# A change to a kernel

A Trainium2 kernel in Tile for eight cores. Each change is traced through the code before it is run; then its result is given, and at the end why.

## The inputs

From the reference program:

~~~python
kernel_name = 'mk_seq_postln_d1_jaxref_r4_b829c3'
~~~

The reference program's inputs, by name, type and shape, before any split over the cores:

~~~text
L0_attn_x: bfloat16 [8, 512, 256]
L0_attn_norm1_w: bfloat16 [256]
L0_attn_norm1_b: bfloat16 [256]
L0_attn_gate_w: bfloat16 [256, 512]
L0_attn_gate_b: bfloat16 [512]
L0_attn_state_w: bfloat16 [256, 256]
L0_attn_state_b: bfloat16 [256]
L0_attn_out_w: bfloat16 [256, 256]
L0_attn_out_b: bfloat16 [256]
L0_attn_norm2_w: bfloat16 [256]
L0_attn_norm2_b: bfloat16 [256]
L0_attn_mlp_w1: bfloat16 [256, 1024]
L0_attn_mlp_b1: bfloat16 [1024]
L0_attn_mlp_w2: bfloat16 [1024, 256]
L0_attn_mlp_b2: bfloat16 [256]
L0_ffn_ln_gamma: bfloat16 [256]
L0_ffn_ln_beta: bfloat16 [256]
L0_ffn_abel_w: bfloat16 [256, 256]
L0_ffn_abel_b: bfloat16 [256]
L0_ffn_moe_gate_w: bfloat16 [256, 8]
L0_ffn_moe_gate_b: bfloat16 [8]
L0_ffn_ew1: bfloat16 [8, 256, 512]
L0_ffn_eb1: bfloat16 [8, 512]
L0_ffn_ew2: bfloat16 [8, 512, 256]
L0_ffn_eb2: bfloat16 [8, 256]
L0_ffn_gens: bfloat16 [3, 256, 256]
L0_ffn_gc_w: bfloat16 [512, 1]
L0_ffn_gc_b: bfloat16 [1]
~~~

## The kernel

This version passes the check below.

~~~python
import math
from contextlib import ExitStack
import concourse.bass as bass
from concourse import mybir
from concourse.kernels.custom_comms.mesh import tile_mesh_allgather_device
from concourse.masks import make_identity
F32 = mybir.dt.float32
F32R = mybir.dt.float32r
BF = mybir.dt.bfloat16
I32 = mybir.dt.int32
ACT = mybir.ActivationFunctionType
OP = mybir.AluOpType
AX = mybir.AxisListType
EPS = 1e-5
NWARM = 15
CHUNKS = ((0,), (1, 2), (3,))
GROUPS = [list(range(8))]
def input_shard_spec():
    return {"L0_attn_x": (("core_a", "core_b", "hbm"), None, None)}
def run(*streams):
    live = [[g, n] for g, n in streams]
    while live:
        for s in list(live):
            for _ in range(s[1]):
                try:
                    next(s[0])
                except StopIteration:
                    live.remove(s)
                    break
def kernel(tc, ins, outs):
    nc = tc.nc
    I = {k.replace("L0_", ""): v for k, v in ins.items()}
    out = outs[0]
    V, S, G, T = nc.vector, nc.scalar, nc.gpsimd, nc.tensor
    with ExitStack() as st:
        const = st.enter_context(tc.sbuf_pool(name="const", bufs=1))
        work = st.enter_context(tc.sbuf_pool(name="work", bufs=2))
        psA = st.enter_context(tc.psum_pool(name="psA", bufs=3))
        psU = st.enter_context(tc.psum_pool(name="psU", bufs=3))
        psX = st.enter_context(tc.psum_pool(name="psX", bufs=1))
        psC = st.enter_context(tc.psum_pool(name="psC", bufs=1))
        def ct(name, shape, dt=F32):
            return const.tile(shape, dt, name=name, tag=name)
        def wt(name, shape, dt=F32, bufs=None, tag=None):
            return work.tile(shape, dt, name=name, tag=tag or name, bufs=bufs)
        def bank(pool, dt=F32, shape=(128, 2, 256)):
            tag = {id(psA): "A", id(psU): "U", id(psX): "X", id(psC): "C"}[id(pool)]
            return pool.tile(list(shape), dt, name="bank" + tag, tag=tag)
        xb = ct("xb", [128, 4, 256], BF)
        xsrc = I["attn_x"][0].rearrange("(t p) d -> p t d", p=128)
        nc.sync.dma_start(out=xb[:, 0:2, :], in_=xsrc[:, 0:2, :])
        nc.sync.dma_start(out=xb[:, 2:4, :], in_=xsrc[:, 2:4, :])
        sw_b = ct("sw_b", [128, 2, 256], BF)
        S.dma_start(out=sw_b[:], in_=I["attn_state_w"].rearrange("(k p) n -> p k n", p=128))
        cols = {}
        def vec_rows(name, keys, eng):
            t = ct(name, [64, 128], BF)
            r = 0
            for key, n in keys:
                src = I[key]
                src = src.rearrange("e (m p) -> (e m) p", p=128) if len(src.shape) == 2 else src.rearrange("(m p) -> m p", p=128)
                eng.dma_start(out=t[r:r + n, :], in_=src)
                cols[key] = (name, r)
                r += n
            return t, r
        vE, nE = vec_rows("vrowE", (("attn_norm1_w", 2), ("attn_norm1_b", 2), ("attn_gate_b", 4), ("attn_state_b", 2)), nc.sync)
        def wr(key, k, n):
            t = ct("w_" + key, [128, k, n], F32R)
            G.dma_start(out=t[:], in_=I[key].rearrange("(k p) n -> p k n", p=128))
            return t
        def wb(src, name, k, n, eng=nc.sync):
            t = ct("w_" + name, [128, k, n], BF)
            eng.dma_start(out=t[:], in_=src.rearrange("(k p) n -> p k n", p=128))
            return t
        gw_b = wb(I["attn_gate_w"], "gate_b16", 2, 512, S)
        idb = ct("idb", [128, 128], BF)
        make_identity(nc, idb[:])
        idf = ct("idf", [128, 128], F32)
        make_identity(nc, idf[:])
        state_w = ct("w_attn_state_w", [128, 2, 256], F32R)
        gate_w = ct("w_attn_gate_w", [128, 2, 512], F32R)
        out_w = ct("w_attn_out_w", [128, 2, 256], F32R)
        G.tensor_copy(gate_w[:, 0, :], gw_b[:, 0, :])
        G.tensor_copy(gate_w[:, 1, :], gw_b[:, 1, :])
        G.tensor_copy(state_w[:], sw_b[:])
        pid = nc.sync.partition_id()
        gi = nc.sync.snap(pid % 3)
        gh = nc.sync.snap((pid // 3) % 2)
        gen = ct("gen", [128, 2, 256], BF)
        for k in range(2):
            r0 = gh * 128 if k == 0 else 128 - gh * 128
            for q in range(2):
                c0 = gh * 128 if q == 0 else 128 - gh * 128
                nc.sync.dma_start(out=gen[:, k, q * 128:(q + 1) * 128],
                                  in_=I["ffn_gens"][bass.ds(gi, 1), bass.ds(r0, 128), bass.ds(c0, 128)].rearrange("o p n -> p (o n)"))
        ow_b = wb(I["attn_out_w"], "out_b16", 2, 256)
        G.tensor_copy(out_w[:], ow_b[:])
        brow = ct("brow", [2, 256], BF)
        nc.sync.dma_start(out=brow[0:1, :], in_=I["attn_out_b"].rearrange("(o n) -> o n", o=1))
        nc.sync.dma_start(out=brow[1:2, :], in_=I["attn_mlp_b2"].rearrange("(o n) -> o n", o=1))
        mlp_w1 = wb(I["attn_mlp_w1"], "mlp1", 2, 1024)
        vL, nL = vec_rows("vrowL", (("attn_norm2_w", 2), ("attn_norm2_b", 2), ("attn_mlp_b1", 8), ("ffn_ln_gamma", 2),
                                    ("ffn_ln_beta", 2), ("ffn_eb1", 32)), nc.sync)
        mlp_w2 = wb(I["attn_mlp_w2"], "mlp2", 8, 256)
        ew1 = ct("ew1", [128, 8, 2, 512], BF)
        ew2 = ct("ew2", [128, 8, 4, 256], BF)
        def ld_e1(e):
            nc.sync.dma_start(out=ew1[:, e:e + 2].rearrange("p e k n -> p (e k) n"), in_=I["ffn_ew1"][e:e + 2].rearrange("e (k p) n -> p (e k) n", p=128))
        def ld_e2(e):
            nc.sync.dma_start(out=ew2[:, e:e + 2].rearrange("p e k n -> p (e k) n"), in_=I["ffn_ew2"][e:e + 2].rearrange("e (k p) n -> p (e k) n", p=128))
        mg_b = wb(I["ffn_moe_gate_w"], "mg_b16", 2, 8)
        moe_gw = ct("moe_gw", [128, 2, 8], F32R)
        G.tensor_copy(moe_gw[:], mg_b[:])
        abel_w = wb(I["ffn_abel_w"], "abel", 2, 256)
        arow = ct("arow", [1, 264], BF)
        nc.sync.dma_start(out=arow[:, 256:264], in_=I["ffn_moe_gate_b"].rearrange("(o n) -> o n", o=1))
        nc.sync.dma_start(out=arow[:, 0:256], in_=I["ffn_abel_b"].rearrange("(o n) -> o n", o=1))
        ld_e1(0)
        eb2 = ct("eb2", [8, 256], BF)
        nc.sync.dma_start(out=eb2[:], in_=I["ffn_eb2"][:, :])
        gcw = ct("gcw", [128, 512], BF)
        nc.sync.dma_start(out=gcw[:], in_=I["ffn_gc_w"].rearrange("a b -> (a b)").rearrange("(o n) -> o n", o=1).to_broadcast([128, 512]))
        gcb = ct("gcb", [128, 1], BF)
        nc.sync.dma_start(out=gcb[:], in_=I["ffn_gc_b"].rearrange("(o n) -> o n", o=1).to_broadcast([128, 1]))
        ld_e2(0)
        for e in (2, 4, 6):
            ld_e1(e)
            ld_e2(e)
        ones = ct("ones", [2, 128], BF)
        V.memset(ones[:], 1.0)
        warm = ct("warm", [128, 1], F32)
        V.memset(warm[:], 0.0)
        epst = ct("epst", [128, 1], F32)
        V.memset(epst[:], EPS)
        def table(name, after):
            ld = S.preload_act_table_set(name)
            for a in after:
                tc.add_manual_dep(ld.ins, a.ins.name, mybir.DependencyInfo(mybir.DependencyClass.NoSync, mybir.DependencyReason.DATA), reason="table order")
            return ld
        def behind(inst, ld):
            tc.add_manual_dep(inst.ins, ld.ins.name, mybir.DependencyInfo(mybir.DependencyClass.NoSync, mybir.DependencyReason.DATA), reason="table order")
        ld0 = table("natural_log_exp_and_others", [])
        mhalf = ct("mhalf", [128, 4], F32)
        G.memset(mhalf[:], -0.5)
        om = ct("om", [128, 128], F32)
        V.memset(om[:], 1.0)
        wz = ct("wz", [128, 256], BF)
        V.memset(wz[:], 0.0)
        iota = ct("iota", [128, 8], F32)
        G.iota(iota[:], pattern=[[1, 8]], base=0, channel_multiplier=0, allow_small_or_imprecise_dtypes=True)
        vecs = {}
        def make_vec(name, rows, n):
            p = bank(psA, BF, (128, 64))
            T.transpose(p[:, :n], rows[:n, :], idb[:n, :n])
            v = ct("v" + name, [128, n], F32)
            V.tensor_copy(v[:], p[:, :n])
            vecs[name] = v
        def col(key, m, n=1):
            name, r = cols[key]
            return vecs[name][:, r + m:r + m + n]
        tab = [ld0]
        ldg = []
        def stats(mv, j, src, tag):
            bs = wt("bs" + tag, [128, 6], bufs=4)
            V.bn_stats(bs[:], src)
            V.bn_aggr(mv[:, j, :], bs[:])
        def rstd_of(mv, n, tag, act=False):
            rs = wt("rs" + tag, [128, n])
            if act:
                behind(S.activation(rs[:], mv[:, :, 1], ACT.Ln, bias=epst[:]), tab[-1])
                last = S.activation(rs[:], rs[:], ACT.Exp, scale=-0.5)
                if tag == "2":
                    ldg.append(table("gelu_and_others", [last]))
            else:
                V.tensor_scalar(rs[:], mv[:, :, 1], EPS, None, op0=OP.add)
                G.tensor_tensor(rs[:], rs[:], mhalf[:, 0:n], op=OP.pow)
            return rs
        def negmul(mv, rs, j, tag):
            t = wt("nm" + tag, [128, 1], bufs=4)
            V.scalar_tensor_tensor(t[:], mv[:, j, 0:1], -1.0, rs, op0=OP.mult, op1=OP.mult)
            return t
        ybuf = ct("ybuf", [128, 2, 512], F32R)
        def front():
            wp = bank(psC, shape=(128, 256))
            for _ in range(NWARM):
                T.matmul(wp[:], lhsT=wz[:, 0:128], rhs=wz[:], start=True, stop=True)
            xtp = bank(psA, BF, (128, 2, 512))
            for t in range(4):
                for f in range(2):
                    T.transpose(xtp[:, f, t * 128:(t + 1) * 128], xb[:, t, f * 128:(f + 1) * 128], idb[:])
            mv = wt("mv1", [128, 4, 2])
            for t in range(4):
                stats(mv, t, xb[:, t, :], "1")
            rs = rstd_of(mv, 4, "1", act=True)
            xT = wt("xT", [128, 2, 512], BF, bufs=1)
            for f in range(2):
                S.copy(xT[:, f, :], xtp[:, f, :])
            make_vec("vrowE", vE, nE)
            wneg = wt("wneg", [128, 2])
            jw = wt("jw", [128, 256], BF, bufs=1)
            for k in range(2):
                S.activation(jw[:], sw_b[:, k, :], ACT.Copy, scale=-1.0 / 256, accum_out=wneg[:, k:k + 1])
            vv = wt("vv", [128, 2, 2])
            V.tensor_tensor(vv[:, :, 0], col("attn_norm1_w", 0, 2), wneg[:], op=OP.mult)
            vhl = wt("vhl", [128, 2, 2], BF)
            V.tensor_copy(vhl[:, :, 0], vv[:, :, 0])
            V.tensor_tensor(vhl[:, :, 1], vv[:, :, 0], vhl[:, :, 0], op=OP.subtract)
            bw = wt("bw", [128, 2])
            V.tensor_tensor(bw[:], col("attn_norm1_b", 0, 2), wneg[:], op=OP.mult)
            V.scalar_tensor_tensor(vv[:, :, 1], col("attn_state_b", 0, 2), 1.0 / 256, bw[:], op0=OP.mult, op1=OP.subtract)
            scp = bank(psU, shape=(128, 2))
            for k in range(2):
                T.matmul(scp[:], lhsT=om[:], rhs=vv[:, k, :], start=k == 0, stop=k == 1)
            sc = wt("sc", [128, 2])
            V.tensor_copy(sc[:], scp[:])
            zrp = bank(psU, shape=(128, 4, 2))
            for t in range(4):
                for k in range(2):
                    T.matmul(zrp[:, t, :], lhsT=xT[:, k, t * 128:(t + 1) * 128], rhs=vhl[:, k, :], start=k == 0, stop=k == 1)
            zr = wt("zr", [128, 4])
            V.tensor_reduce(zr[:], zrp[:], axis=AX.X, op=OP.add)
            V.scalar_tensor_tensor(zr[:], mv[:, :, 0], sc[:, 0:1], zr[:], op0=OP.mult, op1=OP.subtract)
            V.tensor_tensor(zr[:], zr[:], rs[:], op=OP.mult)
            zc = wt("zc", [128, 4])
            V.tensor_scalar(zc[:], zr[:], sc[:, 1:2], 40.0, op0=OP.add, op1=OP.min)
            behind(S.activation(zc[:], zc[:], ACT.Exp), ld0)
            S.activation(zc[:], zc[:], ACT.Ln, bias=1.0)
            dd = wt("dd", [128, 2, 4])
            V.scalar_tensor_tensor(dd[:, 0, :], zr[:], sc[:, 1:2], zc[:], op0=OP.add, op1=OP.max)
            last = S.activation(dd[:, 1, :], dd[:, 0, :], ACT.Exp, scale=-1.0)
            lds = table("silu_and_others", [last])
            xn = wt("xn", [128, 4, 256], bufs=1)
            for t in range(4):
                if t != 1:
                    V.tensor_scalar(xn[:, t, :], xb[:, t, :], mv[:, t, 0:1], rs[:, t:t + 1], op0=OP.subtract, op1=OP.mult)
                else:
                    nm = negmul(mv, rs[:, t:t + 1], t, "1")
                    S.activation(xn[:, t, :], xb[:, t, :], ACT.Identity, bias=nm[:], scale=rs[:, t:t + 1])
            tps = [bank(psA, shape=(128, 512)) for _ in range(2)]
            xnT = wt("xnT", [128, 2, 512], F32R, bufs=1)
            for h in range(2):
                sl = slice(h * 256, h * 256 + 256)
                for f in range(2):
                    for t in (2 * h, 2 * h + 1):
                        T.transpose(tps[f][:, t * 128:(t + 1) * 128], xn[:, t, f * 128:(f + 1) * 128], idf[:])
                S.activation(xnT[:, 0, sl], tps[0][:, sl], ACT.Identity, bias=col("attn_norm1_b", 0), scale=col("attn_norm1_w", 0))
                V.tensor_scalar(xnT[:, 1, sl], tps[1][:, sl], col("attn_norm1_w", 1), col("attn_norm1_b", 1), op0=OP.mult, op1=OP.add)
            dlb, dAb = bank(psX, shape=(128, 512)), bank(psC, shape=(128, 512))
            for q, p in enumerate((dlb, dAb)):
                for t in range(4):
                    T.matmul(p[:, t * 128:(t + 1) * 128], lhsT=dd[:, q, t:t + 1].to_broadcast([128, 128]), rhs=idf[:], start=True, stop=True)
            yield
            dls = wt("dls", [128, 512], bufs=1)
            S.copy(dls[:], dlb[:])
            silus = []
            gt = wt("gt", [128, 2, 512], bufs=1)
            gg = wt("gg", [128, 2, 512], F32R, bufs=1)
            for m in range(4):
                gp = bank(psU, shape=(128, 512))
                for k in range(2):
                    T.matmul(gp[:], lhsT=gate_w[:, k, m * 128:(m + 1) * 128], rhs=xnT[:, k, :], start=k == 0, stop=k == 1)
                silus.append(S.activation((gt if m < 2 else gg)[:, m % 2, :], gp[:], ACT.Silu, bias=col("attn_gate_b", m)))
                behind(silus[-1], lds)
            xg = wt("xg", [128, 2, 512], F32R, bufs=1)
            for m in range(2):
                V.tensor_tensor(xg[:, m, :], xnT[:, m, :].bitcast(F32), gt[:, m, :], op=OP.mult)
            yield
            ups, bps = [], []
            for dst, src in ((ups, xg), (bps, gg)):
                for m in range(2):
                    p = bank(psU if len(ups) + len(bps) < 3 else psA, shape=(128, 512))
                    for k in range(2):
                        T.matmul(p[:], lhsT=state_w[:, k, m * 128:(m + 1) * 128], rhs=src[:, k, :], start=k == 0, stop=k == 1)
                    dst.append(p)
            tab.append(table("natural_log_exp_and_others", silus))
            yield
            v = wt("v", [128, 2, 512], bufs=1, tag="xn")
            ud = wt("ud", [128, 2, 512], bufs=1, tag="gt")
            for c, tl in enumerate(CHUNKS):
                a, b = tl[0] * 128, tl[-1] * 128 + 128
                sl = slice(a, b)
                for m in range(2):
                    V.scalar_tensor_tensor(ud[:, m, sl], ups[m][:, sl], col("attn_state_b", m), dls[:, sl], op0=OP.add, op1=OP.mult)
                for m in range(2):
                    V.scalar_tensor_tensor(v[:, m, sl], bps[m][:, sl], col("attn_state_b", m), ud[:, m, sl], op0=OP.add, op1=OP.mult)
                    init = 0.0 if c == 0 else ybuf[:, m, a - 1:a].bitcast(F32)
                    V.tensor_tensor_scan(ybuf[:, m, sl], dAb[:, sl], v[:, m, sl], init, op0=OP.mult, op1=OP.add)
                if c == 0:
                    make_vec("vrowL", vL, nL)
                yield
        st_ = [dict() for _ in CHUNKS]
        def x1_into(p, t, last):
            T.matmul(p, lhsT=idb[:], rhs=xb[:, t, :], start=True, stop=False)
            if not last:
                T.matmul(p, lhsT=idb[:], rhs=xb[:, t, :], start=False, stop=False)
            r = 1 if last else 2
            T.matmul(p, lhsT=ones[0:r, :], rhs=brow[0:r, :], start=False, stop=False)
            for k in range(2):
                T.matmul(p, lhsT=ybuf[:, k, t * 128:(t + 1) * 128], rhs=out_w[:, k, :], start=False, stop=last and k == 1)
        def normalize(dst, src, mv, rs, j, tag):
            if j % 2 == 0:
                V.tensor_scalar(dst, src, mv[:, j, 0:1], rs, op0=OP.subtract, op1=OP.mult)
            else:
                nm = negmul(mv, rs, j, tag)
                S.activation(dst, src, ACT.Identity, bias=nm[:], scale=rs)
        def pre(c):
            d, tl = st_[c], CHUNKS[c]
            n = len(tl)
            N = n * 128
            x1 = bank(psA, shape=(128, n, 256))
            mv = wt("mv2", [128, n, 2])
            for j in range(n):
                x1_into(x1[:, j, :], tl[j], True)
                stats(mv, j, x1[:, j, :], "2")
            rs = rstd_of(mv, n, "2", act=c == 0)
            yield
            x2 = wt("x2", [128, n, 256], BF, bufs=1)
            for j in range(n):
                normalize(x2[:, j, :], x1[:, j, :], mv, rs[:, j:j + 1], j, "2")
            tp = bank(psA, BF, (128, 2, N))
            for f in range(2):
                for j in range(n):
                    T.transpose(tp[:, f, j * 128:(j + 1) * 128], x2[:, j, f * 128:(f + 1) * 128], idb[:])
            yield
            x2T = wt("x2T", [128, 2, N], BF)
            S.activation(x2T[:, 0, :], tp[:, 0, :], ACT.Identity, bias=col("attn_norm2_b", 0), scale=col("attn_norm2_w", 0))
            V.tensor_scalar(x2T[:, 1, :], tp[:, 1, :], col("attn_norm2_w", 1), col("attn_norm2_b", 1), op0=OP.mult, op1=OP.add)
            yield
            hT = wt("hT", [128, 8, N], BF, bufs=1)
            q = 4 // n
            for h in range(8 // q):
                hp = bank(psA, shape=(128, q, N))
                for mm in range(q):
                    m = q * h + mm
                    for k in range(2):
                        T.matmul(hp[:, mm, :], lhsT=mlp_w1[:, k, m * 128:(m + 1) * 128], rhs=x2T[:, k, :], start=k == 0, stop=k == 1)
                for mm in range(q):
                    m = q * h + mm
                    behind(S.activation(hT[:, m, :], hp[:, mm, :], ACT.Gelu, bias=col("attn_mlp_b1", m)), ldg[0])
                yield
            s = bank(psA, shape=(128, n, 256))
            mv = wt("mv3", [128, n, 2])
            for j in range(n):
                x1_into(s[:, j, :], tl[j], False)
                for k in range(8):
                    T.matmul(s[:, j, :], lhsT=hT[:, k, j * 128:(j + 1) * 128], rhs=mlp_w2[:, k, :], start=False, stop=k == 7)
                stats(mv, j, s[:, j, :], "3")
                yield
            rs = wt("rs3", [128, 2, n])
            V.tensor_scalar(rs[:, 0, :], mv[:, :, 1], 1.0 + EPS, EPS * EPS, op0=OP.mult, op1=OP.add)
            V.tensor_scalar(rs[:, 1, :], mv[:, :, 1], EPS, None, op0=OP.add)
            for i in range(2):
                G.tensor_tensor(rs[:, i, :], rs[:, i, :], mhalf[:, 0:n], op=OP.pow)
            xf = wt("xf", [128, n, 256], bufs=1)
            for j in range(n):
                normalize(xf[:, j, :], s[:, j, :], mv, rs[:, 0, j:j + 1], j, "3")
            yield
            tp = bank(psA, shape=(128, 2, N))
            for f in range(2):
                for j in range(n):
                    T.transpose(tp[:, f, j * 128:(j + 1) * 128], xf[:, j, f * 128:(f + 1) * 128], idf[:])
            yield
            xfT = wt("xfT", [128, 2, N], F32R, bufs=1)
            xfb = wt("xfb", [128, 2, N], BF)
            for f in range(2):
                V.tensor_scalar(xfb[:, f, :], tp[:, f, :], col("ffn_ln_gamma", f), col("ffn_ln_beta", f), op0=OP.mult, op1=OP.add)
                S.activation(xfT[:, f, :], tp[:, f, :], ACT.Identity, bias=col("ffn_ln_beta", f), scale=col("ffn_ln_gamma", f))
            d.update(xfb=xfb)
            yield
            lp = bank(psA, shape=(128, n, 8))
            for j in range(n):
                T.matmul(lp[:, j, :], lhsT=ones[0:1, :], rhs=arow[:, 256:264], start=True, stop=False)
                for k in range(2):
                    T.matmul(lp[:, j, :], lhsT=xfT[:, k, j * 128:(j + 1) * 128], rhs=moe_gw[:, k, :], start=False, stop=k == 1)
            lg = wt("lg", [128, n, 8])
            V.tensor_copy(lg[:], lp[:])
            m8 = wt("m8", [128, n, 8])
            i8 = wt("i8", [128, n, 8], mybir.dt.uint32)
            for j in range(n):
                V.max(m8[:, j, :], lg[:, j, :])
                V.max_index(i8[:, j, :], m8[:, j, :], lg[:, j, :])
            w12 = wt("w12", [128, n, 2])
            V.tensor_tensor(w12[:, :, 0], m8[:, :, 0], m8[:, :, 1], op=OP.subtract)
            V.tensor_tensor(w12[:, :, 1], m8[:, :, 1], m8[:, :, 0], op=OP.subtract)
            S.activation(w12[:], w12[:], ACT.Tanh, scale=0.5)
            fi = wt("fi", [128, n, 2])
            V.tensor_copy(fi[:], i8[:, :, 0:2])
            V.tensor_scalar(w12[:], w12[:], 0.5, 0.5, op0=OP.mult, op1=OP.add)
            W = wt("W", [128, n, 8], BF)
            wa = wt("wa", [128, n, 2, 8])
            for j in range(n):
                for q2 in range(2):
                    V.tensor_scalar(wa[:, j, q2, :], iota[:], fi[:, j, q2:q2 + 1], w12[:, j, q2:q2 + 1], op0=OP.is_equal, op1=OP.mult)
            V.tensor_tensor(W[:], wa[:, :, 0, :], wa[:, :, 1, :], op=OP.add)
            yield
            wbc = wt("wbc", [128, 8, N], BF)
            wT = bank(psA, BF, (8, N))
            for j in range(n):
                T.transpose(wT[:, j * 128:(j + 1) * 128], W[:, j, :], idb[:])
            WT = wt("WT", [8, N], BF)
            V.tensor_copy(WT[:], wT[:])
            d.update(wbc=wbc, WT=WT)
            for e0 in range(0, 8, q):
                wp = bank(psA, shape=(128, q, N))
                for ee in range(q):
                    for j in range(n):
                        T.matmul(wp[:, ee, j * 128:(j + 1) * 128], lhsT=W[:, j, e0 + ee:e0 + ee + 1].to_broadcast([128, 128]),
                                 rhs=idb[:], start=True, stop=True)
                if e0 // q % 2 == 0:
                    V.tensor_copy(wbc[:, e0:e0 + q, :], wp[:])
                else:
                    S.copy(wbc[:, e0:e0 + q, :], wp[:])
                yield
            rs2 = wt("rs2", [128, n])
            irs = wt("irs", [128, n])
            V.reciprocal(irs[:], rs[:, 0, :])
            V.scalar_tensor_tensor(rs2[:], rs[:, 1, :], 2.0, irs[:], op0=OP.mult, op1=OP.mult)
            ap_ = bank(psA, shape=(128, n, 256))
            for j in range(n):
                T.matmul(ap_[:, j, :], lhsT=ones[0:1, :], rhs=arow[:, 0:256], start=True, stop=False)
                for k in range(2):
                    T.matmul(ap_[:, j, :], lhsT=xfb[:, k, j * 128:(j + 1) * 128], rhs=abel_w[:, k, :], start=False, stop=k == 1)
            ab = wt("ab", [128, n, 256])
            S.activation(ab[:], ap_[:], ACT.Gelu)
            yield
            abg = wt("abg", [128, n])
            junk = wt("junk", [128, 256], bufs=1)
            for j in range(n):
                V.scalar_tensor_tensor(junk[:], ab[:, j, :], 0.5, gcw[:, 0:256], op0=OP.mult, op1=OP.mult, accum_out=abg[:, j:j + 1])
            gb2 = wt("gb2", [128, n])
            V.scalar_tensor_tensor(gb2[:], gcb[:].to_broadcast([128, n]), 0.5, abg[:], op0=OP.mult, op1=OP.add)
            base = wt("base", [128, n, 256])
            for j in range(n):
                V.scalar_tensor_tensor(base[:, j, :], xf[:, j, :], rs2[:, j:j + 1], ab[:, j, :], op0=OP.mult, op1=OP.add)
            d.update(ab=ab, gb2=gb2, base=base)
            yield
        def experts(c):
            d, n = st_[c], len(CHUNKS[c])
            N = n * 128
            q = 4 // n
            def l1(e):
                h = wt("h", [128, 4, N], BF, bufs=3)
                for g in range(4 // q):
                    up = bank(psU, shape=(128, q, N))
                    for mm in range(q):
                        m = q * g + mm
                        for k in range(2):
                            T.matmul(up[:, mm, :], lhsT=ew1[:, e, k, m * 128:(m + 1) * 128], rhs=d["xfb"][:, k, :], start=k == 0, stop=k == 1)
                    for mm in range(q):
                        m = q * g + mm
                        S.activation(h[:, m, :], up[:, mm, :], ACT.Gelu, bias=col("ffn_eb1", 4 * e + m))
                return h
            def scale(e, h):
                hs = wt("hs", [128, 4, N], BF, bufs=3)
                V.tensor_tensor(hs[:], h[:], d["wbc"][:, e, :].unsqueeze(1).to_broadcast([128, 4, N]), op=OP.mult)
                return hs
            h = l1(0)
            yield
            for e in range(8):
                hs = scale(e, h)
                if e < 7:
                    h = l1(e + 1)
                    yield
                if e == 0:
                    acc = bank(psC, shape=(128, 2, N))
                    d["acc"] = acc
                    for m in range(2):
                        T.matmul(acc[:, m, :], lhsT=eb2[:, m * 128:(m + 1) * 128], rhs=d["WT"][:], start=m == 0, stop=False, skip_group_check=True)
                for m in range(2):
                    for k in range(4):
                        T.matmul(acc[:, m, :], lhsT=ew2[:, e, k, m * 128:(m + 1) * 128], rhs=hs[:, k, :], start=False,
                                 stop=e == 7 and k == 3, skip_group_check=True)
                yield
        def esb(name, dt=F32R, bufs=1):
            return work.tile([128, 2, 256], dt, name=name, tag=name, bufs=bufs)
        flip = [0]
        def ebank():
            flip[0] ^= 1
            return bank(psX if flip[0] or flip[0:] == [2] else psC)
        def eprod(lT, rr, pool=None):
            p = bank(pool) if pool is not None else ebank()
            for m in range(2):
                for k in range(2):
                    T.matmul(p[:, m, :], lhsT=lT[:, k, m * 128:(m + 1) * 128], rhs=rr[:, k, :], start=k == 0, stop=k == 1)
            return p
        def etrans(src, dst, pool=None):
            p = bank(pool) if pool is not None else ebank()
            s32 = src[:].bitcast(F32)
            for a in range(2):
                for b in range(2):
                    T.transpose(p[:, a, b * 128:(b + 1) * 128], s32[:, b, a * 128:(a + 1) * 128], idf[:])
            S.copy(dst[:], p[:])
        every = ct("every", [128, 8, 256], F32)
        def expm_mine():
            NS = 4
            q = 2.0 ** -NS
            cf = [1.0 / math.factorial(k) for k in range(8)]
            A = esb("eA")
            G.tensor_copy(A[:], gen[:])
            AT = esb("eAT")
            p = bank(psX, BF, (128, 2, 256))
            for a in range(2):
                for b in range(2):
                    T.transpose(p[:, a, b * 128:(b + 1) * 128], gen[:, b, a * 128:(a + 1) * 128], idb[:])
            S.copy(AT[:], p[:])
            kI = ct("kI", [128, 8, 128], F32R)
            for k, c in enumerate(cf):
                G.tensor_scalar(kI[:, k, :], idf[:], c * q if k % 4 == 1 else c, None, op0=OP.mult)
            B2, B2T, B3, B4T = (esb(n) for n in ("eB2", "eB2T", "eB3", "eB4T"))
            S.mul(B2[:], eprod(AT, A)[:], q * q)
            S.mul(B2T[:], eprod(A, AT)[:], q * q)
            S.mul(B3[:], eprod(AT, B2)[:], q)
            V.tensor_copy(B4T[:], eprod(B2, B2T)[:])
            yield
            def poly(pm, m, k0, first):
                for i, src in ((1, A), (2, B2), (3, B3)):
                    T.matmul(pm, lhsT=kI[:, k0 + i, :], rhs=src[:, m, :], start=first and i == 1, stop=False, skip_group_check=True)
                T.matmul(pm[:, m * 128:(m + 1) * 128], lhsT=kI[:, k0, :], rhs=kI[:, 0, :], start=False, stop=True, skip_group_check=True)
            Tm = esb("eT")
            p = ebank()
            for m in range(2):
                poly(p[:, m, :], m, 4, True)
            V.tensor_copy(Tm[:], p[:])
            yield
            E = esb("eE", bufs=2)
            p = ebank()
            for m in range(2):
                for k in range(2):
                    T.matmul(p[:, m, :], lhsT=B4T[:, k, m * 128:(m + 1) * 128], rhs=Tm[:, k, :], start=k == 0, stop=False, skip_group_check=True)
                poly(p[:, m, :], m, 0, False)
            V.tensor_copy(E[:], p[:])
            ET = esb("eET", bufs=2)
            etrans(E, ET)
            yield
            for i in range(NS - 1):
                p, pT = eprod(ET, E), eprod(E, ET)
                E, ET = esb("eE", bufs=2), esb("eET", bufs=2)
                V.tensor_copy(E[:], p[:])
                S.copy(ET[:], pT[:])
                yield
            p = ebank()
            fin = esb("eFin", F32)
            for k in range(2):
                T.matmul(p[:, 0, :], lhsT=ET[:, k, 0:128], rhs=E[:, k, :], start=k == 0, stop=k == 1)
            V.tensor_copy(fin[:, 0, :], p[:, 0, :])
            tile_mesh_allgather_device(tc, every[:], fin[:, 0, :], "R p f -> S p R f", replica_groups=GROUPS)
        R = ct("R", [128, 2, 258], F32R)
        def rot():
            Er = []
            for i in range(3):
                t = esb(("eB2", "eB2T", "eB3")[i])
                G.tensor_copy(t[:, 0, :], every[:, i, :])
                for q in range(2):
                    G.tensor_copy(t[:, 1, q * 128:(q + 1) * 128], every[:, i + 3, (1 - q) * 128:(2 - q) * 128])
                Er.append(t)
            yield
            E1T, E0T, M = esb("eA"), esb("eB4T"), esb("eT")
            etrans(Er[1], E1T, psX)
            yield
            etrans(Er[0], E0T, psX)
            yield
            V.tensor_copy(M[:], eprod(E1T, Er[2], psX)[:])
            yield
            p = eprod(E0T, M, psX)
            S.copy(R[:, :, 0:256], p[:])
            rg = wt("rg", [128, 2, 2])
            V.memset(rg[:], 0.0)
            jk = wt("junk", [128, 256], bufs=1)
            for k in range(2):
                V.scalar_tensor_tensor(jk[:], R[:, k, 0:256].bitcast(F32), 1.0, gcw[:, 256:512], op0=OP.mult, op1=OP.mult, accum_out=rg[:, k, 0:1])
            V.tensor_copy(R[:, :, 256:258], rg[:])
            yield
        def tail(c):
            d, tl = st_[c], CHUNKS[c]
            n = len(tl)
            N = n * 128
            mT = wt("mT", [128, 2, N], F32R, bufs=1)
            V.tensor_copy(mT[:, 0, :], d["acc"][:, 0, :])
            S.copy(mT[:, 1, :], d["acc"][:, 1, :])
            yield
            r = wt("r", [128, n, 256], bufs=1)
            th = wt("th", [128, n])
            mv = wt("mv5", [128, n, 2])
            for j in range(n):
                rp = bank(psX, shape=(128, 258)) if j == 0 else bank(psA, shape=(128, 258))
                for k in range(2):
                    T.matmul(rp[:], lhsT=mT[:, k, j * 128:(j + 1) * 128], rhs=R[:, k, :], start=k == 0, stop=k == 1)
                S.activation(th[:, j:j + 1], rp[:, 256:257], ACT.Tanh, bias=d["gb2"][:, j:j + 1], scale=0.5)
                V.tensor_tensor(r[:, j, :], rp[:, 0:256], d["ab"][:, j, :], op=OP.subtract)
                gq = wt("gq", [128, 1])
                V.tensor_scalar(gq[:], th[:, j:j + 1], 0.5, 0.5, op0=OP.mult, op1=OP.add)
                V.scalar_tensor_tensor(r[:, j, :], r[:, j, :], gq[:], d["base"][:, j, :], op0=OP.mult, op1=OP.add)
                stats(mv, j, r[:, j, :], "5")
                yield
            rs = rstd_of(mv, n, "5")
            o = wt("o", [128, n, 256], BF)
            for j in range(n):
                normalize(o[:, j, :], r[:, j, :], mv, rs[:, j:j + 1], j, "5")
            yield
            allo = ct(f"allo{c}", [128, 8, n * 256], BF)
            tile_mesh_allgather_device(tc, allo[:], o[:].rearrange("p t d -> p (t d)"), "R p f -> S p R f", replica_groups=GROUPS)
            for j in range(n):
                a = tl[j] * 128
                nc.sync.dma_start(out=out[:, a:a + 128, :].rearrange("r p d -> p r d"), in_=allo[:, :, j * 256:(j + 1) * 256])
            yield
        for g in (front(), pre(0), expm_mine(), pre(1), experts(0), rot(), tail(0), pre(2), experts(1), tail(1), experts(2), tail(2)):
            run((g, 1))
~~~

## The check

Each version is built for the chip and then run in the instruction-level simulator with its race detector on. The run must end, and the outputs must be finite and agree with the reference within bounds. A version can fail by a data race, a semaphore race, a deadlock, NaN or inf, wrong values, a read of memory that it has not written, or a refusal by the build. The simulator fills memory that was never written with NaN and refuses most reads of bytes that still belong to an earlier tile. Tile gives a tile its slot at its first write; tiles of one tag take their slots in the order in which the code first writes them, while other ready work may be reordered; a deadlock over slots is found when the kernel is built. The race detector takes semaphore waits and drains, with what follows from them, as order. Queue order serves between TensorE's matmuls and transposes, except in the row-tile case below; on another engine it does not order a compute instruction's write after an earlier compute instruction's read, whatever the distance. It also counts as data races, when nothing orders them, two engines on one PSUM bank and 32-partition quadrant, reads included; two matmuls from different row tiles of one tiling mode into one bank and quadrant; and two Pool instructions in which different Q7 cores both read or both write the same 16 partitions, the cores being counted from each operand's start partition. A wait on an engine's compute instruction covers its earlier compute instructions. Most reads of SBUF or PSUM bytes last written under another tensor's name are refused, padding included.

## Change 1, to the kernel above

~~~diff
--- before.py
+++ after.py
@@ -35,8 +35,9 @@
     with ExitStack() as st:
         const = st.enter_context(tc.sbuf_pool(name="const", bufs=1))
         work = st.enter_context(tc.sbuf_pool(name="work", bufs=2))
-        psA = st.enter_context(tc.psum_pool(name="psA", bufs=3))
-        psU = st.enter_context(tc.psum_pool(name="psU", bufs=3))
+        psA = st.enter_context(tc.psum_pool(name="psA", bufs=2))
+        psB = st.enter_context(tc.psum_pool(name="psB", bufs=2))
+        psU = st.enter_context(tc.psum_pool(name="psU", bufs=2))
         psX = st.enter_context(tc.psum_pool(name="psX", bufs=1))
         psC = st.enter_context(tc.psum_pool(name="psC", bufs=1))
         def ct(name, shape, dt=F32):
@@ -44,7 +45,7 @@
         def wt(name, shape, dt=F32, bufs=None, tag=None):
             return work.tile(shape, dt, name=name, tag=tag or name, bufs=bufs)
         def bank(pool, dt=F32, shape=(128, 2, 256)):
-            tag = {id(psA): "A", id(psU): "U", id(psX): "X", id(psC): "C"}[id(pool)]
+            tag = {id(psA): "A", id(psB): "B", id(psU): "U", id(psX): "X", id(psC): "C"}[id(pool)]
             return pool.tile(list(shape), dt, name="bank" + tag, tag=tag)
         xb = ct("xb", [128, 4, 256], BF)
         xsrc = I["attn_x"][0].rearrange("(t p) d -> p t d", p=128)
@@ -268,7 +269,7 @@
             ups, bps = [], []
             for dst, src in ((ups, xg), (bps, gg)):
                 for m in range(2):
-                    p = bank(psU if len(ups) + len(bps) < 3 else psA, shape=(128, 512))
+                    p = bank(psU if len(ups) < 2 else psB, shape=(128, 512))
                     for k in range(2):
                         T.matmul(p[:], lhsT=state_w[:, k, m * 128:(m + 1) * 128], rhs=src[:, k, :], start=k == 0, stop=k == 1)
                     dst.append(p)
@@ -307,7 +308,8 @@
             d, tl = st_[c], CHUNKS[c]
             n = len(tl)
             N = n * 128
-            x1 = bank(psA, shape=(128, n, 256))
+            pp = (psA, psB)[c % 2]
+            x1 = bank(pp, shape=(128, n, 256))
             mv = wt("mv2", [128, n, 2])
             for j in range(n):
                 x1_into(x1[:, j, :], tl[j], True)
@@ -317,7 +319,7 @@
             x2 = wt("x2", [128, n, 256], BF, bufs=1)
             for j in range(n):
                 normalize(x2[:, j, :], x1[:, j, :], mv, rs[:, j:j + 1], j, "2")
-            tp = bank(psA, BF, (128, 2, N))
+            tp = bank(pp, BF, (128, 2, N))
             for f in range(2):
                 for j in range(n):
                     T.transpose(tp[:, f, j * 128:(j + 1) * 128], x2[:, j, f * 128:(f + 1) * 128], idb[:])
@@ -329,7 +331,7 @@
             hT = wt("hT", [128, 8, N], BF, bufs=1)
             q = 4 // n
             for h in range(8 // q):
-                hp = bank(psA, shape=(128, q, N))
+                hp = bank(pp, shape=(128, q, N))
                 for mm in range(q):
                     m = q * h + mm
                     for k in range(2):
@@ -338,7 +340,7 @@
                     m = q * h + mm
                     behind(S.activation(hT[:, m, :], hp[:, mm, :], ACT.Gelu, bias=col("attn_mlp_b1", m)), ldg[0])
                 yield
-            s = bank(psA, shape=(128, n, 256))
+            s = bank(pp, shape=(128, n, 256))
             mv = wt("mv3", [128, n, 2])
             for j in range(n):
                 x1_into(s[:, j, :], tl[j], False)
@@ -355,7 +357,7 @@
             for j in range(n):
                 normalize(xf[:, j, :], s[:, j, :], mv, rs[:, 0, j:j + 1], j, "3")
             yield
-            tp = bank(psA, shape=(128, 2, N))
+            tp = bank(pp, shape=(128, 2, N))
             for f in range(2):
                 for j in range(n):
                     T.transpose(tp[:, f, j * 128:(j + 1) * 128], xf[:, j, f * 128:(f + 1) * 128], idf[:])
@@ -367,7 +369,7 @@
                 S.activation(xfT[:, f, :], tp[:, f, :], ACT.Identity, bias=col("ffn_ln_beta", f), scale=col("ffn_ln_gamma", f))
             d.update(xfb=xfb)
             yield
-            lp = bank(psA, shape=(128, n, 8))
+            lp = bank(pp, shape=(128, n, 8))
             for j in range(n):
                 T.matmul(lp[:, j, :], lhsT=ones[0:1, :], rhs=arow[:, 256:264], start=True, stop=False)
                 for k in range(2):
@@ -394,14 +396,14 @@
             V.tensor_tensor(W[:], wa[:, :, 0, :], wa[:, :, 1, :], op=OP.add)
             yield
             wbc = wt("wbc", [128, 8, N], BF)
-            wT = bank(psA, BF, (8, N))
+            wT = bank(pp, BF, (8, N))
             for j in range(n):
                 T.transpose(wT[:, j * 128:(j + 1) * 128], W[:, j, :], idb[:])
             WT = wt("WT", [8, N], BF)
             V.tensor_copy(WT[:], wT[:])
             d.update(wbc=wbc, WT=WT)
             for e0 in range(0, 8, q):
-                wp = bank(psA, shape=(128, q, N))
+                wp = bank(pp, shape=(128, q, N))
                 for ee in range(q):
                     for j in range(n):
                         T.matmul(wp[:, ee, j * 128:(j + 1) * 128], lhsT=W[:, j, e0 + ee:e0 + ee + 1].to_broadcast([128, 128]),
@@ -415,7 +417,7 @@
             irs = wt("irs", [128, n])
             V.reciprocal(irs[:], rs[:, 0, :])
             V.scalar_tensor_tensor(rs2[:], rs[:, 1, :], 2.0, irs[:], op0=OP.mult, op1=OP.mult)
-            ap_ = bank(psA, shape=(128, n, 256))
+            ap_ = bank(pp, shape=(128, n, 256))
             for j in range(n):
                 T.matmul(ap_[:, j, :], lhsT=ones[0:1, :], rhs=arow[:, 0:256], start=True, stop=False)
                 for k in range(2):
@@ -473,10 +475,8 @@
                 yield
         def esb(name, dt=F32R, bufs=1):
             return work.tile([128, 2, 256], dt, name=name, tag=name, bufs=bufs)
-        flip = [0]
         def ebank():
-            flip[0] ^= 1
-            return bank(psX if flip[0] or flip[0:] == [2] else psC)
+            return bank(psX)
         def eprod(lT, rr, pool=None):
             p = bank(pool) if pool is not None else ebank()
             for m in range(2):
@@ -490,6 +490,9 @@
                 for b in range(2):
                     T.transpose(p[:, a, b * 128:(b + 1) * 128], s32[:, b, a * 128:(a + 1) * 128], idf[:])
             S.copy(dst[:], p[:])
+        def evac(dst, p, scale=1.0):
+            V.tensor_scalar(dst[:, 0, :], p[:, 0, :], scale, None, op0=OP.mult)
+            S.mul(dst[:, 1, :], p[:, 1, :], scale)
         every = ct("every", [128, 8, 256], F32)
         def expm_mine():
             NS = 4
@@ -507,10 +510,10 @@
             for k, c in enumerate(cf):
                 G.tensor_scalar(kI[:, k, :], idf[:], c * q if k % 4 == 1 else c, None, op0=OP.mult)
             B2, B2T, B3, B4T = (esb(n) for n in ("eB2", "eB2T", "eB3", "eB4T"))
-            S.mul(B2[:], eprod(AT, A)[:], q * q)
-            S.mul(B2T[:], eprod(A, AT)[:], q * q)
-            S.mul(B3[:], eprod(AT, B2)[:], q)
-            V.tensor_copy(B4T[:], eprod(B2, B2T)[:])
+            evac(B2, eprod(AT, A), q * q)
+            evac(B2T, eprod(A, AT), q * q)
+            evac(B3, eprod(AT, B2), q)
+            evac(B4T, eprod(B2, B2T))
             yield
             def poly(pm, m, k0, first):
                 for i, src in ((1, A), (2, B2), (3, B3)):
@@ -520,7 +523,7 @@
             p = ebank()
             for m in range(2):
                 poly(p[:, m, :], m, 4, True)
-            V.tensor_copy(Tm[:], p[:])
+            evac(Tm, p)
             yield
             E = esb("eE", bufs=2)
             p = ebank()
@@ -528,15 +531,15 @@
                 for k in range(2):
                     T.matmul(p[:, m, :], lhsT=B4T[:, k, m * 128:(m + 1) * 128], rhs=Tm[:, k, :], start=k == 0, stop=False, skip_group_check=True)
                 poly(p[:, m, :], m, 0, False)
-            V.tensor_copy(E[:], p[:])
+            evac(E, p)
             ET = esb("eET", bufs=2)
             etrans(E, ET)
             yield
             for i in range(NS - 1):
-                p, pT = eprod(ET, E), eprod(E, ET)
-                E, ET = esb("eE", bufs=2), esb("eET", bufs=2)
-                V.tensor_copy(E[:], p[:])
-                S.copy(ET[:], pT[:])
+                F, FT = esb("eE", bufs=2), esb("eET", bufs=2)
+                evac(F, eprod(ET, E))
+                evac(FT, eprod(E, ET))
+                E, ET = F, FT
                 yield
             p = ebank()
             fin = esb("eFin", F32)
@@ -582,7 +585,7 @@
             th = wt("th", [128, n])
             mv = wt("mv5", [128, n, 2])
             for j in range(n):
-                rp = bank(psX, shape=(128, 258)) if j == 0 else bank(psA, shape=(128, 258))
+                rp = bank(psX, shape=(128, 258))
                 for k in range(2):
                     T.matmul(rp[:], lhsT=mT[:, k, j * 128:(j + 1) * 128], rhs=R[:, k, :], start=k == 0, stop=k == 1)
                 S.activation(th[:, j:j + 1], rp[:, 256:257], ACT.Tanh, bias=d["gb2"][:, j:j + 1], scale=0.5)
@@ -603,5 +606,5 @@
                 a = tl[j] * 128
                 nc.sync.dma_start(out=out[:, a:a + 128, :].rearrange("r p d -> p r d"), in_=allo[:, :, j * 256:(j + 1) * 256])
             yield
-        for g in (front(), pre(0), expm_mine(), pre(1), experts(0), rot(), tail(0), pre(2), experts(1), tail(1), experts(2), tail(2)):
+        for g in (front(), pre(0), pre(1), expm_mine(), experts(0), pre(2), rot(), tail(0), experts(1), tail(1), experts(2), tail(2)):
             run((g, 1))
~~~

### Trace

1. The hunks, in order.
 - Pools: psA goes 3 to 2 slots, psU 3 to 2, and a new psB has 2. psX and psC keep 1 each.
 - `bank`: gains the tag "B".
 - front: `ups` in U, `bps` in B.
 - pre: every `bank(psA, ...)` becomes `bank(pp, ...)`, with A for c = 0 and 2 and B for c = 1.
 - `ebank`: always psX; `flip` is removed.
 - `evac`: new helper, with VectorE on half 0 and ScalarE on half 1 of one bank.
 - expm_mine: the `S.mul` and `V.tensor_copy` evacuations become `evac`. The squaring loop allocates F, FT before its products.
 - tail: `rp` always in psX.
 - Final order: expm_mine moves after pre(1), and pre(2) moves ahead of rot and tail(0).

2. PSUM count. The pools hold 2 + 2 + 2 + 1 + 1 = 8 banks. The largest tile is [128, 2, 256] fp32, which is 2048 bytes, one bank. The Trainium skill gives 8 banks of 2 KiB per partition, so the total fits exactly.

3. front under the smaller pools. Tag A takes `xtp`, the `vrowE` transpose and the two `tps`. `xtp` is released by the `S.copy` into `xT`, and the `vrowE` bank by its `V.tensor_copy`, neither of which needs a `tps` tile. So two slots serve. Tag U takes `scp`, `zrp`, four `gp`, then two `ups`. Each `gp` is freed by its Silu activation.
 `p = bank(psU if len(ups) < 2 else psB, ...)`: on the first two trips `len(ups)` is 0 and 1, giving U. For the `bps` trips it is 2, giving B twice. The scans read both `ups` and both `bps`, and the `vrowL` bank is on A, whose `tps` are already consumed. No slot cycle here.

4. `evac`. Question: do `V.tensor_scalar(dst[:, 0, :], p[:, 0, :], ...)` and `S.mul(dst[:, 1, :], p[:, 1, :], scale)` collide on one bank? They are two reading engines on one bank and the same quadrants, and the Trainium skill's PSUM page says that even a read against a read raises PSUM_COLLISION. However, both operands belong to one tile `p`, and Tile serialises a same-bank pair of different engines within a tensor. That closes the race.
 Operands: each instruction has one PSUM input and an SBUF F32R output, legal for both engines. Scales are q*q, q*q, q and 1.0, as in the removed lines. Both halves of `dst` get written.

5. The squaring loop. First trip: E0 and ET0 are live, and F takes the second slot of `eE`. `evac(F, eprod(ET, E))` uses psX once. The next `eprod(E, ET)` waits for that bank's two readers, which depend on nothing later. FT takes the second slot of `eET`. Second trip: F needs E0's slot, whose last readers are the first trip's products, both earlier. The third and last trip repeats this. The names E, ET are reassigned only after both products, so each product reads the old pair. The values are unchanged.
 psX otherwise: `dlb` is released by `S.copy(dls...)` before expm needs it. Closed.

6. psC: `dAb` is followed by `acc` of experts(0), with expm no longer on C. `acc` of experts(1) waits for tail(0)'s mT copies, which come before it in the code. That leaves no cycle by itself.

7. Final order. Which tiles of pre(0) are still needed when pre(2) is issued? pre stores `d.update(ab=ab, gb2=gb2, base=base)`, and only tail reads these. `wt("ab", [128, n, 256])` passes no bufs, so it takes the pool's 2. pre(0) and pre(1) fill both slots. The code order is now pre(0), pre(1), expm, experts(0), pre(2), rot, tail(0).
 ab of chunk 2 is first written by `S.activation(ab[:], ap_[:], ACT.Gelu)`. It needs the slot of chunk 0's `ab` (last reader in tail(0): `V.tensor_tensor(r[:, j, :], rp[:, 0:256], d["ab"][:, j, :], op=OP.subtract)`) or of chunk 1's (last reader in tail(1)). Tail(0) is later in the code in either case.

8. That is not yet a deadlock, since other ready work may be reordered ahead. Question: can tail(0) run while pre(2)'s Gelu is blocked? Its `rp` is now in psX, so the `ap_` bank held in A does not block it. `mT` needs `acc` from experts(0), which is complete by then. `rp` also needs `rhs=R[:, k, :]`, which is all 258 columns. Columns 256 and 257 come from `V.tensor_copy(R[:, :, 256:258], rg[:])`, and `rg` comes from rot's `V.scalar_tensor_tensor(jk[:], ..., accum_out=rg[:, k, 0:1])`.

9. What does `jk` need? `jk = wt("junk", [128, 256], bufs=1)`. pre has `junk = wt("junk", [128, 256], bufs=1)`, so pool and tag are the same and there is one slot. Tiles of one tag are first written in code order, and pre(2)'s `junk` now comes before rot's `jk`. The first write of pre(2)'s `junk` is `V.scalar_tensor_tensor(junk[:], ab[:, j, :], 0.5, gcw[:, 0:256], ...)`, which reads chunk 2's `ab`.

10. The chain closes:
 - rot's `jk` waits for pre(2)'s `junk` to be written and released.
 - That `junk` waits for chunk 2's `ab`.
 - That `ab` waits for a slot held until tail(0) (or tail(1)) has read its `ab`.
 - tail(0) waits for `rp`, then `R`, then `rg`, then rot's `jk`.
 tail(1) needs the same `R`, so which of the two slots frees first makes no difference. In the former order rot and tail(0) preceded pre(2): `junk` of pre(1) was written with a free `ab` slot, then `jk`, then tail(0) freed chunk 0's `ab`. The move creates the cycle.

11. Remaining tags crossed by the move. `gb2` and `base` also have 2 slots and three tiles, and wait on tail(0) in the same way. `wbc`, `WT` and `xfb` of chunk 0 end with experts(0), before pre(2), so they are free. `xf` (bufs=1) of chunk 1 ends at chunk 1's `base`, inside pre(1). Only the `ab` group combined with `junk` closes a loop.

12. Weighing. The PSUM sums, the `evac` reads and the loop rotation all close. The loop through `ab` (2 slots) and `junk` (1 slot) depends on data edges and on the fixed first-write order within a tag, so it holds on every schedule. The forecast is that the build's slot allocation finds a deadlock, with pre(2)'s Gelu into `ab` waiting on tail(0) and rot's `jk` waiting behind pre(2)'s `junk`.

Verdict before the run: it deadlocks (chance of passing: 4 in 100).

### Result

The version deadlocked.

~~~text
concourse.bass_interp.DeadlockException: Deadlock detected!
Tile ab_1191 (needed by I-1192, InstActivation from kernel.py::426) is waiting for a slot of tag 'ab' (without tag= or offset=, a tile's tag is its name) of pool 'work' (bufs=2); all of that tag's slots are held by ab_517, ab_712.
Tile bankC_1553 (needed by I-1554, InstMatmult from kernel.py::470) is waiting for a slot of tag 'C' of pool 'psC' (bufs=1); all of that tag's slots are held by bankC_1307.
Tile mT_1478 (needed by I-1479, InstTensorCopy from kernel.py::581) is waiting for a slot of tag 'mT' (without tag= or offset=, a tile's tag is its name) of pool 'work' (bufs=1); all of that tag's slots are held by mT_1245.
Tile hs_1612 (needed by I-1613, InstTensorTensor from kernel.py::457) is waiting for a slot of tag 'hs' (without tag= or offset=, a tile's tag is its name) of pool 'work' (bufs=3); all of that tag's slots are held by hs_1537, hs_1564, hs_1588.
Tile h_1662 (needed by I-1672, InstActivation from kernel.py::453) is waiting for a slot of tag 'h' (without tag= or offset=, a tile's tag is its name) of pool 'work' (bufs=3); all of that tag's slots are held by h_1590, h_1614, h_1638.
If the tiles on a line above must be live at the same time, raise bufs= for their tag or give some of them another tag.
Core 0, ins I-1195, InstTensorScalarPtr from kernel.py::431 deadlocked waiting for instruction I-1192, InstActivation from kernel.py::426 to complete in instruction I-1195
Core 0, ins I-1197, InstTensorScalarPtr from kernel.py::433 deadlocked waiting for instruction I-1195, InstTensorScalarPtr from kernel.py::431 to complete in instruction I-1197
Core 0, ins I-1199, InstTensorScalarPtr from kernel.py::436 deadlocked waiting for instruction I-1192, InstActivation from kernel.py::426 to complete in instruction I-1199
Core 0, ins I-1242, InstTensorScalarPtr from kernel.py::573 deadlocked waiting for instruction I-1195, InstTensorScalarPtr from kernel.py::431 to start in instruction I-1242
[cut]
~~~

## Trying a fix

Step 10 already found this loop. `ab_1191` waits for `ab_517` or `ab_712`; I-1195 is pre(2)'s `junk`, waiting for Gelu I-1192; I-1242 is rot's `jk`, waiting for I-1195. The moved `pre(2)` set it off. `jk` needs a slot outside `junk`; the order can stay.

~~~diff
--- before.py
+++ after.py
@@ -569,5 +569,5 @@
             rg = wt("rg", [128, 2, 2])
             V.memset(rg[:], 0.0)
-            jk = wt("junk", [128, 256], bufs=1)
+            jk = wt("jk", [128, 256], bufs=1, tag="dls")
             for k in range(2):
                 V.scalar_tensor_tensor(jk[:], R[:, k, 0:256].bitcast(F32), 1.0, gcw[:, 256:512], op0=OP.mult, op1=OP.mult, accum_out=rg[:, k, 0:1])
~~~

The `dls` slot is last read by front's `ud` products, so rot can fill `R` without pre(2). Tail(0) then frees one slot each of `ab`, `gb2` and `base`, and its `rp` uses psX, outside pre(2)'s psA. The 1024 bytes fit the existing 2048-byte slot, so SBUF does not grow. The main risk is a fault in the later chunks or in `evac` that the deadlock hid; Tile should order the shared-bank reads. Chance of passing: 88 in 100.

The patched version passed the check.

The run confirms that moving rot's `jk` out of the `junk` slot cures the deadlock with the new order kept, and that no second fault that the check finds was hidden behind it; it was not run on a chip. The patch gives up none of the change, but `jk` now also waits for front's last read of `dls`. A third `ab` slot is another place to mend. No run tested any other hunk alone.

## Why change 1 failed

The rule that decides the case is the check's: tiles of one tag are first written in code order, so reordering of other ready work cannot carry rot's `jk` past pre(2)'s `junk` in their common tag. That order holds whatever the tag's bufs, and the message has I-1242 waiting for I-1195 to start; by this rule a second `junk` slot alone would not open the loop.

On a chip. The build stops while the instructions are being ordered, so no program exists and nothing reaches a chip.

The trace in hindsight. Steps 7 to 10 decided it and reached the real cause. Step 11 stands: `gb2` and `base` also wait on tail(0), but pre(2) writes them after `junk`, so they do not close the loop. The recounts hold: 8 banks, two `ab` slots for three chunks, one `junk` slot. Step 1 is loose on expm_mine: `V.tensor_copy(fin[:, 0, :], p[:, 0, :])` stays, and the squaring loop's `S.copy(ET[:], pT[:])` also becomes `evac`. Step 3 names the wrong readers: the `ud` and `v` products read `ups` and `bps`, while the scans read `dAb` and `v`. Its conclusion does not change.

The deadlock settles that other ready work cannot rescue the order; by itself it does not settle steps 3 to 6. The patched version leaves the lines of those steps alone and passes, which bears out that they bring no fault the check finds. The message's lines for tags C, `mT`, `hs` and `h` are consequences of the stalled tails: they are gone once `jk` has another slot.

To carry over. When a producer stage is moved ahead of the consumer of an earlier chunk, count the chunks live per tag against bufs, and then check whether that consumer needs, even through another stage, any tag, whatever its bufs, in which the moved stage must now write first and can do so only behind a tile that waits for that consumer.
